# A change to a kernel

A Trainium2 kernel in raw Bass. Each change is traced through the code before it is run; then its result is given, and at the end why.

## The inputs

From the reference program:

~~~python
kernel_name = 'mk_vit_tower_d1_tok_img1024_r4_3bfeac'
~~~

The reference program's inputs, by name, type and shape:

~~~text
x: float32 [16, 4, 128, 256]
L0_tok_w1: float32 [32, 128]
L0_tok_b1: float32 [32]
L0_tok_w2: float32 [512, 32]
L0_tok_b2: float32 [512]
L0_attn_W_qkv: float32 [768, 256]
L0_attn_b_qkv: float32 [768]
L0_attn_W_o: float32 [256, 256]
L0_attn_b_o: float32 [256]
L0_ffn_gate_w: float32 [64, 256]
L0_ffn_gate_bias: float32 [64]
L0_ffn_eg_w: float32 [64, 128, 256]
L0_ffn_eu_w: float32 [64, 128, 256]
L0_ffn_ed_w: float32 [64, 256, 128]
L0_ffn_sg_w: float32 [256, 256]
L0_ffn_su_w: float32 [256, 256]
L0_ffn_sd_w: float32 [256, 256]
~~~

## The kernel

This version passes the check below. Parts that the changes do not touch are left out, as marked.

~~~python
import concourse.bass as bass
from concourse import mybir
from contextlib import ExitStack
F32 = mybir.dt.float32
BF16 = mybir.dt.bfloat16
I32 = mybir.dt.int32
ALU = mybir.AluOpType
ACT = mybir.ActivationFunctionType
AX = mybir.AxisListType.X
SP, PE, POOL = mybir.EngineType.SP, mybir.EngineType.PE, mybir.EngineType.Pool
SCALAR, VECTOR = mybir.EngineType.Activation, mybir.EngineType.DVE
P = 128
NB = 16
NG = 4
D = 256
KT = D // P
TOKENS = NB * P
HID = 32
HEADS, HD = 16, 16
GH = 4
NGRP = HEADS // GH
E, INTER, TOPK = 64, 128, 6
EG, TOPG = 8, 4
EPS = 1e-5
BIG = 3.0e38
NEG = -1.0e30
REGION = TOKENS + P
SLOTS = E * REGION
ROW = D + 2
W_AT, TO_AT = D, D + 1
NTILES = (TOKENS * TOPK - E) // P + E
U = 12
SURE = TOKENS * TOPK // P
G = 6
TURNS = -(-(NTILES - SURE) // G)
NT = SURE + TURNS * G
NTAB = NT + 2
RING = 8
NY = 4
NFIN = 6
NROW = 4
TAIL_AHEAD = 2
AT_ONCE = 3
DEAD = 20
NOWHERE = 1 << 30
WCOLS = KT * 2 * INTER + D
_at = 0
C_AT = {}
# ... lines 49 to 52 left out
C_COLS = _at
def wait(eng, sem, n):
    if not isinstance(n, int) or n > 0:
        eng.wait_ge(sem, n)
def build(nc, x, w1t, b1, w2t, b2, wqkv, bqkv, wo, bo, gate, gbias, sgu, sd, wexp, const, out):
    ds = bass.ds
    slots_dram = nc.dram_tensor("slot_rows", (SLOTS + DEAD * P, ROW), F32, kind="Internal").ap()
    y_dram = nc.dram_tensor("y_rows", (TOKENS * TOPK + NY * P, D), F32, kind="Internal").ap()
    with ExitStack() as ctx:
        def sb(name, shape, dt=F32):
            return ctx.enter_context(nc.sbuf_tensor(name, shape, dt))
        def psum(name, *banks):
            return ctx.enter_context(nc.psum_tensor(name, [P, *banks, 512], F32))
        def sem(name):
            return ctx.enter_context(nc.semaphore(name))
        const_sb = sb("const_sb", [P, C_COLS])
        def c(name, rows=P):
            at, n = C_AT[name]
            return const_sb[0:rows, at:at + n]
# ... lines 72 to 165 left out
        def row_of(img):
            n = img % NROW
            return row[:, n, :, :] if n < NROW - 2 else early_rows[:, n - NROW + 2, :, :]
# ... lines 169 to 176 left out
        at += 4 * 2 * D
        fin_sb = flat[:, at:at + NFIN * TOPK * D].rearrange("p (i k n) -> p i k n", k=TOPK, n=D)
        xt = probt[:, 0:2, 0:KT, :]
        silu, hm, ht = probt[:, 2:4, 0, :], probt[:, 2:4, 1, :], probt[:, 2:4, 2, :]
        ps_low = psum("ps_low", NGRP)
        ps = [ps_low[:, i, :] for i in range(NGRP)] + [psum(f"ps{i}")[:] for i in range(NGRP, 8)]
        psQ, psO, psA, psX, psC = ps[0:4], ps[4], ps[5], ps[6], ps[7]
        psS, psT = ps[0:2], ps[2:4]
        psG, psU, psD, psL = ps[0:2], ps[2:4], ps[4:6], ps[4:8]
        s = {}
        def S(name):
            if name not in s:
                s[name] = sem(name)
            return s[name]
        weights_in = {name: S(f"{name}_in") for name in ("w1", "b1", "w2", "b2", "wqkv", "bqkv", "wo", "bo", "gbias",
                                                         "gate", "sgu", "sd")}
        const_in = S("const_in")
        x_in = [S(f"x_in{i}") for i in range(7)]
        for name in ("consts_ready", "sum_act", "sum_dve", "tok_chain", "tok_hid", "tok_tanh",
                     "tok_h", "bv_spread", "bv_projected", "bias_joined", "tok_w", "tok_shift", "tok_exp",
                     "mix_chain", "ln1_done", "xn_transposed", "xnt_ready", "qk_done", "q_ready", "k_ready",
                     "qk_bias", "v_done", "v_ready", "scores_done", "shift_parts", "shift_ready", "shift_turned",
                     "shift_copied", "keyed_done", "exp_done", "pv_done", "ot_ready", "ot_turned", "c2_chain", "o_ready",
                     "o_transposed", "ont_ready", "bias_split", "bias_rows", "proj_done", "ln_chain", "x2_ready", "var_ready", "root_ready", "rooted", "rows_ready", "first_stats", "half_set",
                     "x2_transposed", "x2t_ready", "gate_done", "gate_tanh", "g_chain", "score_read", "sel_ready",
                     "pos_done", "key_read", "d_chain", "pool_step", "gu_done", "gu_silu", "sh_chain", "counted",
                     "shared_done", "h2_ready", "row_ready", "t_chain", "t_count", "t_cum", "t_past", "t_rows",
                     "tab_ready", "xt_done", "xt_ready",
                     "up_done", "silu_done", "h_ready", "h_turned", "ht_ready", "down_done", "pads_zero", "pads_ready", "y_ready",
                     "fin_half", "fin_two", "fin_pair", "fin_ready"):
            S(name)
        scattered = [S(f"scattered{i}") for i in range(NROW)]
        padded = S("padded")
        w_in = [S(f"w_in{q}") for q in range(U)]
        xt_in = [S(f"xt_in{q}") for q in range(U)]
        y_out = [S(f"y_out{a}") for a in range(NY)]
        stored = S("stored")
        fin_in = [S(f"fin_in{j}") for j in range(NFIN)]
        block = ctx.enter_context(nc.Block())
        def image_loop(eng, step, first, last):
            for b in range(first, last + 1):
                step(b, b % 2)
        PARTS = ((0, 1), (1, 4), (4, 8), (8, 12), (12, NB))
        PART_AT = {0: 2, 3: 3, 7: 4}
        ACT_SUMS = {-3: (0, 1, 2), -1: (4, 5), 0: (8,), 1: (9,), 2: (10, 11), 3: (12,), 4: (13,), 5: (14,), 6: (15,)}
        DVE_SUMS = {-3: (3,), -1: (6, 7)}
        def part_at(part):
            bank, col = ((psA, 0), (psX, 0), (psC, 0), (psC, E), (psC, E))[part]
            n = PARTS[part][1] - PARTS[part][0]
            return bank[0:HID, col:col + n], bank[:, col:col + NG * n]
        TABLES = 4
        MUL_AT = {2: 1, 8: 2, 13: 3}
        def has(b, lo=0, hi=NB - 1):
            return not isinstance(b, int) or lo <= b <= hi
        def tile_loop(eng, step, first, drain):
            for t in range(first, SURE):
                step(t)
            more = eng.value_load(more_turns[0:1, 0:1], min_val=0, max_val=TURNS)
            def turns(j):
                n = SURE + G * j
                if j == TURNS:
                    drain(n)
                    return
                with eng.If(more < j + 1):
                    drain(n)
                with eng.Else():
                    for t in range(n, n + G):
                        step(t)
                    turns(j + 1)
            turns(0)
        def loaded(src, engine, most):
            why = "the table's making bounds it for any counts"
            _, vals = nc.values_load_multi_w_load_instructions(src, engines=[engine], min_val=0, max_val=max(most),
                                                               skip_runtime_bounds_check_because=why)
            return [nc.s_assert_within(v, 0, m, skip_runtime_bounds_check_because=why)
                    for v, m in zip(vals, most)]
        @block.sync
        def _(sp):
            def load_image(j):
                sp.dma_start(x_sb[:, j, :, :], x[j].rearrange("g c d -> c g d")).then_inc(x_in[j], 16)
            load_image(0)
            sp.dma_start(w1_sb[:], w1t).then_inc(weights_in["w1"], 16)
            sp.dma_start(b1_sb[:], b1).then_inc(weights_in["b1"], 16)
            sp.dma_start(w2_sb[:], w2t).then_inc(weights_in["w2"], 16)
            sp.dma_start(b2_sb[:], b2).then_inc(weights_in["b2"], 16)
            load_image(1)
            sp.dma_start(const_sb[:], const).then_inc(const_in, 16)
            load_image(2)
            load_image(3)
            sp.dma_start(wqkv_sb[:], wqkv).then_inc(weights_in["wqkv"], 16)
            sp.dma_start(bqkv_sb[:], bqkv).then_inc(weights_in["bqkv"], 16)
            sp.dma_start(wo_sb[:], wo).then_inc(weights_in["wo"], 16)
# ... lines 269 to 283 left out
            def load_weights(t):
                u, uq = t + 1, (t + 1) % U
                at, slot, ex, fresh = loaded(tab_i[0:1, ds(u, 1), :].rearrange("p a b -> p (a b)"), SP,
                                             (SLOTS + (DEAD - 1) * P, RING - 1, E - 1, 1))
                wait(sp, S("down_done"), u - RING + 1)
                sp.dma_start(wring[:, ds(slot, 1), :], wexp[ds(ex, 1)].rearrange("a p d -> p a d"),
                             cond=fresh).then_inc(w_in[uq], 16)
                row_at[t] = at
            def load_tile(t):
                u, uq = t + 1, (t + 1) % U
                if t not in row_at:
                    load_weights(t)
                wait(sp, y_out[uq % NY], 16 * ((u - U) // NY + 1))
                sp.dma_start(xring[:, uq, :], slots_dram[ds(row_at.pop(t), P), :]).then_inc(xt_in[uq], 16)
            def load_rows(b):
                wait(sp, S("fin_ready"), b - NFIN + 1)
                sp.dma_start(fin_sb[:, b % NFIN, :, :].rearrange("p k d -> p (k d)"),
                             y_dram[b * P * TOPK:(b + 1) * P * TOPK, :].rearrange(
                                 "(p k) d -> p (k d)", k=TOPK)).then_inc(fin_in[b % NFIN], 16)
            def drain(n):
                sp.wait_ge(xt_in[n % U], 16 * (n // U + 1))
                sp.wait_ge(w_in[n % U], 16 * (n // U + 1))
                for a in range(NY):
                    sp.wait_ge(y_out[a], 16 * ((n - 1 - a) // NY + 1))
                for b in range(NFIN):
                    load_rows(b)
# ... lines 310 to 319 left out
        def _(pool):
# ... lines 321 to 325 left out
            def roots(lo, hi, n, to):
                nc.gpsimd.tensor_tensor(rs[:, to, lo:hi], rv[:, lo:hi], minus_half[:, lo:hi], ALU.pow).then_inc(
                    S("rooted"), 1)
                pool.wait_ge(S("rooted"), n)
                nc.gpsimd.tensor_tensor(mrs[:, to, lo:hi], nm[:, lo:hi], rs[:, to, lo:hi], ALU.mult).then_inc(
                    S("root_ready"), 1)
# ... lines 332 to 337 left out
            def split(ins, n):
                ins.then_inc(S("bias_split"), 1)
                pool.wait_ge(S("bias_split"), n)
# ... lines 341 to 351 left out
            def step(b, par):
                e = b - 3
                def scatter(choices):
                    for k in choices:
                        nc.gpsimd.indirect_dma_start(
                            out=slots_dram,
                            out_offset=bass.IndirectOffsetOnAxis(ap=slot_ix[:, e % NROW, k:k + 1], axis=0),
                            in_=row_of(e)[:, k, :], in_offset=None).then_inc(scattered[e % NROW], 16)
                ahead = TAIL_AHEAD if has(e) and b <= NB else 0
                if ahead:
                    pool.wait_ge(S("rows_ready"), e + 1)
                    pool.wait_ge(S("row_ready"), e + 1)
                    scatter(range(ahead))
                if -2 < b <= NB:
                    pool.wait_ge(S("var_ready"), 2 * b + 8)
                    wait(pool, S("ln1_done"), min(b + 2, NB))
                    wait(pool, S("rows_ready"), b - 2)
                    roots(0 if has(b + 3) else 1, 2 if has(b - 1) else 1, b + 4, par)
                if has(e):
                    pool.wait_ge(S("rows_ready"), e + 1)
                    pool.wait_ge(S("row_ready"), e + 1)
                    pool.sem_inc(S("pool_step"), 1)
                    scatter(range(ahead, TOPK))
# ... lines 375 to 392 left out
        def _(act):
            summed = [0]
            def sum_image(b):
                act.wait_ge(x_in[min(b, 3 + b // 4)], 16)
                if summed[0]:
                    act.wait_ge(S("sum_act"), summed[0])
                summed[0] += 1
                nc.scalar.activation(junk, x_sb[:, b, :, :].rearrange("p g d -> p (g d)"), ACT.Identity,
                                     accum_out=xsum[:, b:b + 1]).then_inc(S("sum_act"), 1)
            def mixing_tanh(part):
                lo, hi = PARTS[part]
                act.wait_ge(S("tok_hid"), 2 * part + 1)
                nc.scalar.activation(gel[:, 3, lo:hi], gel[:, 2, lo:hi], ACT.Tanh, scale=0.7978845608028654).then_inc(
                    S("tok_tanh"), 1)
            def mixing_exp(part):
                lo, hi = PARTS[part]
                act.wait_ge(S("tok_shift"), part + 1)
                nc.scalar.activation(wexpd[:, lo:hi, :], wshift[:, lo:hi, :], ACT.Exp).then_inc(S("tok_exp"), 1)
            sum_image(0)
            mixing_tanh(0)
            sum_image(1)
            mixing_exp(0)
            sum_image(2)
            def shared_silu(j):
                for m in range(2):
                    act.wait_ge(S("gu_done"), 4 * j + m + 1)
                    wait(act, S("sh_chain"), 2 * (j - 1) + m + 1)
                    nc.scalar.activation(sth[:, m, :], psG[m][:], ACT.Silu).then_inc(S("gu_silu"), 1)
            def step(b, par):
                a, v, cc, d, q = b + 2, b + 1, b - 1, b - 2, 1 - par
                def exp(g):
                    act.wait_ge(S("keyed_done"), b + 1)
                    wait(act, S("pv_done"), NGRP * (b - 1) + g + 1)
                    nc.scalar.activation(probt[:, g].rearrange("p a k -> p (a k)"), psQ[g][:], ACT.Exp).then_inc(
                        S("exp_done"), 1)
                def keys(m):
                    for half in range(2):
                        last = nc.scalar.activation(kpair[:, par, m, half, :], psA[:, (2 + m) * P:(3 + m) * P],
                                                    ACT.Identity, bias=bk_half[:, m, half:half + 1],
                                                    scale=c("half")[:, half:half + 1])
                    last.then_inc(S("k_ready"), 1)
                def queries(m):
                    nc.scalar.activation(qt[:, par, m, :], psA[:, m * P:(m + 1) * P], ACT.Identity,
                                         bias=bq_small[:, m:m + 1], scale=HD ** -0.5).then_inc(S("q_ready"), 1)
                if has(d):
                    act.wait_ge(S("root_ready"), b + 3)
                    wait(act, scattered[d % NROW], 16 * TOPK * (d // NROW))
                    nc.scalar.activation(row_of(d)[:, 0, 0:D], h_all[:, d, :], ACT.Identity, bias=mrs[:, q, 1:2],
                                         scale=rs[:, q, 1:2]).then_inc(S("x2_ready"), 1)
                if has(a) and a >= 2:
                    act.wait_ge(S("root_ready"), b + 3)
                    wait(act, S("xn_transposed"), a - 1)
                    nc.scalar.activation(xn[:, par, :], h_all[:, a, :], ACT.Identity, bias=mrs[:, q, 0:1],
                                         scale=rs[:, q, 0:1]).then_inc(S("ln1_done"), 1)
                for img in ACT_SUMS.get(b, ()):
                    sum_image(img)
                if b > 1 and b - 1 in PART_AT:
                    mixing_exp(PART_AT[b - 1])
                if has(v):
                    act.wait_ge(S("v_done"), v + 1)
                    wait(act, S("pv_done"), NGRP * (v - 1))
                    nc.scalar.copy(vaug[:, q, :, 0:HD], psA[:, 0:D].rearrange("p (h d) -> p h d", d=HD)).then_inc(
                        S("v_ready"), 1)
                if has(cc):
                    act.wait_ge(S("o_transposed"), cc + 1)
                    wait(act, S("proj_done"), cc)
                    nc.scalar.copy(ont[:].rearrange("p a k -> p (a k)"), psC[:, 0:D]).then_inc(S("ont_ready"), 1)
                if has(d):
                    act.wait_ge(S("x2_transposed"), d + 1)
                    nc.scalar.copy(x2t_all[:, d, :], psX[:, 0:D]).then_inc(S("x2t_ready"), 1)
                if has(b):
                    act.wait_ge(S("shift_turned"), b + 1)
                    wait(act, S("keyed_done"), b)
                    nc.scalar.copy(shift_t[:], psO[:, 0:P]).then_inc(S("shift_copied"), 1)
                if has(a):
                    act.wait_ge(S("xn_transposed"), a + 1)
                    wait(act, S("v_done"), a - 1)
                    nc.scalar.copy(xnt[:, par].rearrange("p a k -> p (a k)"), psA[:, 0:D]).then_inc(
                        S("xnt_ready"), 1)
                if b == -2:
                    mixing_tanh(1)
                    mixing_exp(1)
                if has(d):
                    act.wait_ge(S("gate_done"), d + 1)
                    wait(act, S("score_read"), d)
                    nc.scalar.activation(gth[:], psX[:, 0:E], ACT.Tanh, scale=0.5).then_inc(S("gate_tanh"), 1)
                    nc.scalar.activation(row_of(d)[:, 1:TOPK, 0:D],
                                         h_all[:, d, :].unsqueeze(1).to_broadcast([P, TOPK - 1, D]),
                                         ACT.Identity, bias=mrs[:, q, 1:2], scale=rs[:, q, 1:2]).then_inc(
                        S("rows_ready"), 1)
                if b in PART_AT:
                    mixing_tanh(PART_AT[b])
                if has(b):
                    for g in range(NGRP):
                        exp(g)
                if has(a):
                    if b == -2:
                        act.wait_ge(S("qk_bias"), 2)
                    act.wait_ge(S("qk_done"), a + 1)
                    wait(act, S("keyed_done"), a - 1)
                    for m in range(2):
                        queries(m)
                    for m in range(2):
                        keys(m)
                if has(b):
                    act.wait_ge(S("pv_done"), NGRP * (b + 1))
                    wait(act, S("ot_turned"), b)
                    nc.scalar.copy(ot_sb[:].rearrange("p a k -> p (a k)"), psO[:]).then_inc(S("ot_ready"), 1)
                if b == 0:
                    mixing_exp(2)
                if isinstance(b, int) and b == NB + 1:
                    shared_silu(0)
            image_loop(act, step, -2, NB + 1)
            act.wait_ge(S("tab_ready"), TABLES)
            nc.scalar.activation(silu[:, 0, :], silu[:, 1, :], ACT.Silu)
            def turned(v):
                act.wait_ge(S("h_turned"), v + 1)
                wait(act, S("down_done"), v - 1)
                nc.scalar.copy(ht[:, v % 2, :], ps[4 + v % 2][:, 0:P]).then_inc(S("ht_ready"), 1)
            def tile_step(t):
                u = t + 1
                act.wait_ge(S("xt_done"), u + 1)
                wait(act, S("up_done"), u - 1)
                nc.scalar.copy(xt[:, u % 2].rearrange("p a k -> p (a k)"), psT[u % 2][:, 0:D]).then_inc(
                    S("xt_ready"), 1)
                if t >= 0:
                    act.wait_ge(S("up_done"), t + 1)
                    wait(act, S("h_ready"), t - 1)
                    nc.scalar.activation(silu[:, t % 2, :], psS[t % 2][:, 0:INTER], ACT.Silu).then_inc(
                        S("silu_done"), 1)
                if t >= 1:
                    turned(t - 1)
            tile_loop(act, tile_step, -1, lambda n: turned(n - 1))
            for j in range(1, 4):
                shared_silu(j)
            for b in range(NB):
                act.wait_ge(S("fin_ready"), b + 1)
                act.dma_start(out[b * P:(b + 1) * P, :], h_all[:, b, :]).then_inc(stored, 16)
            act.wait_ge(stored, 16 * NB)
        @block.vector
        def _(dve):
            tok = [0]
            def link(ins, chain, base, count):
                count[0] += 1
                ins.then_inc(S(chain), 1)
                dve.wait_ge(S(chain), base + count[0])
            def start(chain):
                dve.sem_clear(S(chain))
                return [0]
# ... lines 542 to 553 left out
            def sum_image(b):
                dve.wait_ge(x_in[min(b, 3 + b // 4)], 16)
                nc.vector.reduce_sum(xsum[:, b:b + 1], x_sb[:, b, :, :].rearrange("p g d -> p (g d)"),
                                     axis=AX).then_inc(S("sum_dve"), 1)
            def lk(ins):
                link(ins, "tok_chain", 0, tok)
            def hidden(part):
                lo, hi = PARTS[part]
                at = part_at(part)[0]
                dve.wait_ge(weights_in["b1"], 16)
                dve.wait_ge(S("tok_h"), part + 1)
                g = [gel[:, k, lo:hi] for k in range(5)]
                lk(nc.vector.tensor_scalar(g[0], at, 1.0 / D, b1_sb[:, 0:1], ALU.mult, ALU.add))
                lk(nc.vector.tensor_tensor(g[1], g[0], g[0], ALU.mult))
                lk(nc.vector.tensor_scalar(g[1], g[1], 0.044715, 1.0, ALU.mult, ALU.add))
                nc.vector.tensor_tensor(g[2], g[0], g[1], ALU.mult).then_inc(S("tok_hid"), 1)
            def constants():
                dve.wait_ge(const_in, 16)
# ... lines 572 to 575 left out
                nc.vector.tensor_copy(before_b[:], c("before"))
                nc.vector.tensor_copy(base_b[:], c("ebase"))
                nc.vector.tensor_copy(upto_b[:], c("upto", E)).then_inc(S("consts_ready"), 1)
            def gelu(part):
                lo, hi = PARTS[part]
                g = [gel[:, k, lo:hi] for k in range(5)]
                dve.wait_ge(S("tok_tanh"), part + 1)
                nc.vector.scalar_tensor_tensor(out=g[4], in0=g[3], scalar=1.0, in1=g[0],
                                               op0=ALU.add, op1=ALU.mult).then_inc(S("tok_hid"), 1)
            def shift(part):
                lo, hi = PARTS[part]
                n, at = hi - lo, part_at(part)[1]
                dve.wait_ge(S("tok_w"), part + 1)
                dve.wait_ge(weights_in["b2"], 16)
                lk(nc.vector.scalar_tensor_tensor(
                    out=wtok[:, lo:hi, :], in0=at.rearrange("p (g b) -> p b g", g=NG), scalar=0.5,
                    in1=b2_sb[:].unsqueeze(1).to_broadcast([P, n, NG]), op0=ALU.mult, op1=ALU.add))
                lk(nc.vector.tensor_reduce(wsm[:, 0, lo:hi], wtok[:, lo:hi, :], axis=AX, op=ALU.max))
                nc.vector.tensor_tensor(wshift[:, lo:hi, :], wtok[:, lo:hi, :],
                                        wsm[:, 0, lo:hi].unsqueeze(2).to_broadcast([P, n, NG]),
                                        ALU.subtract).then_inc(S("tok_shift"), 1)
            def weights(part):
                lo, hi = PARTS[part]
                n = hi - lo
                dve.wait_ge(S("tok_exp"), part + 1)
                lk(nc.vector.tensor_reduce(wsm[:, 1, lo:hi], wexpd[:, lo:hi, :], axis=AX, op=ALU.add))
                lk(nc.vector.reciprocal(wsm[:, 2, lo:hi], wsm[:, 1, lo:hi]))
                lk(nc.vector.tensor_tensor(wtok[:, lo:hi, :], wexpd[:, lo:hi, :],
                                           wsm[:, 2, lo:hi].unsqueeze(2).to_broadcast([P, n, NG]), ALU.mult))
            hidden(0)
            gelu(0)
            shift(0)
            constants()
            weights(0)
            def image(t, img):
                return t[:, ds(img, 1), :].rearrange("p a d -> p (a d)")
# ... lines 612 to 622 left out
            def apply(src, dst, which):
                return nc.vector.tensor_scalar(dst, src, mv[:, which, 0:1], rs[:, 1, which:which + 1],
                                               ALU.subtract, ALU.mult)
            def terms(lo, hi):
                nc.vector.tensor_scalar(rv[:, lo:hi], mv[:, lo:hi, 1], EPS, None, ALU.add).then_inc(S("var_ready"), 1)
                nc.vector.tensor_scalar(nm[:, lo:hi], mv[:, lo:hi, 0], -1.0, None, ALU.mult).then_inc(
                    S("var_ready"), 1)
            def nmax_of(b, half):
                dve.wait_ge(S("scores_done"), b + 1)
                two = slice(2 * half, 2 * half + 2)
                nc.vector.tensor_reduce(nmax[:, two, :], ps_low[:, two, :].rearrange("p g (a k) -> p g a k", a=GH),
                                        axis=AX, op=ALU.max, negate=True).then_inc(S("shift_parts"), 1)
            def shift_of(b, part):
                dve.wait_ge(S("shift_parts"), 3 * b + 2 + part)
                if part == 0:
                    wait(dve, S("shift_turned"), b)
                    nc.vector.tensor_copy(shift_b[:, :, 0:GH], nmax[:]).then_inc(S("shift_parts"), 1)
                else:
                    nc.vector.tensor_tensor(shift_b[:, :, GH:2 * GH], nmax[:], shift_b[:, :, 0:GH],
                                            ALU.subtract).then_inc(S("shift_ready"), 1)
            o3 = psX[:].rearrange("p (h d) -> p h d", d=2 * HD)
            def den_of(cc):
                dve.wait_ge(S("ot_turned"), cc + 1)
                nc.vector.reciprocal(rden[:], o3[:, :, HD:HD + 1].rearrange("p h o -> p (h o)")).then_inc(
                    S("c2_chain"), 1)
            def normalise(cc):
                dve.wait_ge(S("c2_chain"), cc + 1)
                wait(dve, S("o_transposed"), cc)
                nc.vector.tensor_tensor(o_sb[:].rearrange("p (h d) -> p h d", d=HD), o3[:, :, 0:HD],
                                        rden[:].unsqueeze(2).to_broadcast([P, HEADS, HD]), ALU.mult).then_inc(
                    S("o_ready"), 1)
            ROUTE = 11
            NEEDS = {2: 1, 3: 2, 4: 3, 5: 4, 6: 5, 7: 6, 8: 6, 9: 7, 10: 8}
# ... lines 656 to 667 left out
                def done(ins):
                    ins.then_inc(S("g_chain"), 1)
# ... lines 670 to 693 left out
            def destinations(d):
                dve.wait_ge(S("x2_ready"), d + 1)
                at = C_AT["dest"][0]
                nc.vector.tensor_copy(row_of(d)[:, :, TO_AT:TO_AT + 1].rearrange("p k o -> p (k o)").bitcast(I32),
                                      const_sb[:, ds(at + TOPK * d, TOPK)].bitcast(I32))
            def place(d, q, k):
                if k == 0:
                    dve.sem_clear(S("d_chain"))
                    dve.wait_ge(S("pos_done"), d + 1)
                    nc.vector.tensor_tensor(key[:], psC[:, 0:E], sel_b[:, q, :], ALU.mult).then_inc(S("key_read"), 1)
                elif k == 7:
                    nc.vector.tensor_tensor(selsum[:, 0:E], selsum[:, 0:E], sel_b[:, q, :], ALU.add).then_inc(
# ... lines 706 to 728 left out
            def shared_mul(j):
                for m in range(2):
                    dve.wait_ge(S("gu_silu"), 2 * j + m + 1)
                    dve.wait_ge(S("gu_done"), 4 * j + 3 + m)
                    wait(dve, S("shared_done"), 4 * (j - 1))
                    nc.vector.tensor_tensor(sht[:, j % 2, m, :], sth[:, m, :], psU[m][:], ALU.mult).then_inc(
                        S("sh_chain"), 1)
            def shared_out(j):
                for n in range(4):
                    hb = h_all[:, 4 * j + n, :]
                    dve.wait_ge(S("shared_done"), 4 * j + n + 1)
                    nc.vector.tensor_tensor(hb, hb, psD[n % 2][:, 0:D], ALU.add).then_inc(S("h2_ready"), 1)
            def step(b, par):
                a, v, cc, d, e, q = b + 3, b + 1, b - 1, b - 2, b - 3, 1 - par
                if b == 1:
                    weights(2)
                    dve.wait_ge(weights_in["gbias"], 16)
                    lk(nc.vector.tensor_scalar(gbias_half[:], gbias_sb[:], 0.5, None, ALU.add))
                lo, hi = 0 if has(a) else 1, 2 if has(cc) else 1
                ln = [0]
                def norm_step(ins):
                    ins.then_inc(S("ln_chain"), 1)
                    ln[0] += 1
                def aggregate():
                    at = ln[0]
                    dve.wait_ge(S("root_ready"), b + 3)
                    for w in range(lo, hi):
                        dve.wait_ge(S("ln_chain"), at)
                        norm_step(nc.vector.bn_aggr(mv[:, w, :], st[:, w, :]))
                def root_terms():
                    dve.wait_ge(S("ln_chain"), ln[0])
                    terms(lo, hi)
                def placed(k):
                    if has(e):
                        place(e, q, k)
                def routed(k):
                    if has(d):
                        route(d, par, k)
                def mixed(g):
                    if has(a):
                        mix(a, g)
                mixed(0)
                mixed(1)
                if has(b):
                    nmax_of(b, 0)
                if has(cc):
                    den_of(cc)
                placed(0)
                if has(e):
                    if b in PART_AT:
                        hidden(PART_AT[b])
                    if b - 1 in PART_AT:
                        shift(PART_AT[b - 1])
                if has(cc):
                    normalise(cc)
                if has(b):
                    nmax_of(b, 1)
                placed(1)
                if has(b):
                    shift_of(b, 0)
                    shift_of(b, 1)
                placed(3)
                mixed(2)
                placed(2)
                placed(4)
                mixed(3)
                if b == -1:
                    for img in DVE_SUMS[-1]:
                        sum_image(img)
                if b == 0:
                    hidden(2)
                placed(5)
                if hi > lo:
                    dve.sem_clear(S("ln_chain"))
                if has(cc):
                    dve.wait_ge(S("proj_done"), cc + 1)
                    norm_step(nc.vector.tensor_tensor(image(h_all, cc), image(h_all, cc), psC[:, D:2 * D], ALU.add))
                placed(6)
                if has(d):
                    destinations(d)
                if has(cc):
                    dve.wait_ge(S("ln_chain"), 1)
                    norm_step(nc.vector.bn_stats(st[:, 1, :], image(h_all, cc)))
                placed(7)
                for k in range(0, 6):
                    routed(k)
                if has(a):
                    dve.wait_ge(S("mix_chain"), NG)
                    norm_step(nc.vector.bn_stats(st[:, 0, :], image(h_all, a)))
                routed(6)
                if hi > lo:
                    aggregate()
                routed(7)
                if hi > lo:
                    root_terms()
                for k in range(8, ROUTE):
                    routed(k)
                if b in PART_AT:
                    gelu(PART_AT[b])
                if b == 0:
                    shift(2)
                if b > 1 and b - 1 in PART_AT:
                    weights(PART_AT[b - 1])
            def first_norm(n):
                mix(n, 0)
                for g in range(1, NG):
                    mix(n, g)
                dve.wait_ge(S("mix_chain"), NG)
                nc.vector.bn_stats(st[:, n, :], image(h_all, n)).then_inc(S("ln_chain"), 1)
                dve.wait_ge(S("ln_chain"), n + 1)
                nc.vector.bn_aggr(mv[:, n, :], st[:, n, :]).then_inc(S("first_stats"), 1)
                dve.wait_ge(S("first_stats"), n + 1)
                terms(n, n + 1)
            def first_apply(n):
                dve.wait_ge(S("root_ready"), n + 1)
                apply(image(h_all, n), xn[:, n, :], n).then_inc(S("ln1_done"), 1)
            first_norm(0)
            for img in DVE_SUMS[-3]:
                sum_image(img)
            first_apply(0)
            hidden(1)
            dve.wait_ge(weights_in["bqkv"], 16)
            nc.vector.tensor_scalar(bq_small[:], bqkv_sb[:, 0:2], HD ** -0.5, None, ALU.mult).then_inc(S("qk_bias"), 1)
            nc.vector.tensor_tensor(bk_half[:], bqkv_sb[:, 2:4].unsqueeze(2).to_broadcast([P, 2, 2]),
                                    c("half").unsqueeze(1).to_broadcast([P, 2, 2]), ALU.mult).then_inc(S("qk_bias"), 1)
            gelu(1)
            nc.vector.tensor_copy(bv_wide[:], bqkv_sb[:, 4:6].unsqueeze(2).to_broadcast([P, KT, P])).then_inc(
                S("bv_spread"), 1)
            shift(1)
            weights(1)
            first_norm(1)
            first_apply(1)
            dve.wait_ge(weights_in["bo"], 16)
            dve.wait_ge(S("bv_projected"), 1)
            nc.vector.tensor_tensor(bo_sb[:], bo_sb[:], psC[:, 0:D], ALU.add).then_inc(S("bias_joined"), 1)
            image_loop(dve, step, -1, NB + 2)
            tn = [0]
            def lt(ins):
                link(ins, "t_chain", 0, tn)
            dve.wait_ge(S("t_count"), 1)
            nc.vector.tensor_copy(n_f[:], psX[0:E, 0:1])
            nc.vector.tensor_copy(n_first[:], psX[0:1, E:E + 1])
            lt(nc.vector.tensor_scalar(cnt_i[:, 0:1], psX[0:E, 0:1], float(P - 1), None, ALU.add))
            lt(nc.vector.tensor_single_scalar(cnt_i[:, 1:2], cnt_i[:, 0:1], 7, ALU.arith_shift_right))
            lt(nc.vector.tensor_copy(nt_f[:, 1:2], cnt_i[:, 1:2]))
            nc.vector.tensor_scalar(nt_f[:, 2:3], nt_f[:, 1:2], 0.0, None, ALU.is_gt)
            nc.vector.tensor_tensor(nt_f[:, 3:4], psX[0:E, 1:2], n_f[:], ALU.subtract)
            nc.vector.tensor_copy(nt_b[:], nt_f[:, 1:2]).then_inc(S("t_rows"), 1)
            dve.wait_ge(S("t_cum"), 1)
            lt(nc.vector.tensor_copy(cum[:], psX[0:E, 0:1]))
            nc.vector.tensor_scalar(past[:], c("tile", E), cum[:, 0:1], None, ALU.is_ge).then_inc(S("t_rows"), 1)
            dve.wait_ge(S("t_past"), 1)
            ex, before, rank = (psX[0:1, k * NTAB:(k + 1) * NTAB] for k in range(3))
            lt(nc.vector.tensor_tensor(tab[:, 1, :], c("tile", 1), before, ALU.subtract))
            lt(nc.vector.tensor_scalar(tab[:, 1, :], tab[:, 1, :], float(P), None, ALU.mult))
            lt(nc.vector.scalar_tensor_tensor(out=tab[:, 4, :], in0=psC[0:1, 0:NTAB], scalar=n_first[:, 0:1],
                                              in1=tab[:, 1, :], op0=ALU.add, op1=ALU.subtract))
            lt(nc.vector.scalar_tensor_tensor(out=tab[:, 2, :], in0=ex, scalar=float(REGION), in1=tab[:, 4, :],
# ... lines 887 to 894 left out
            nc.vector.tensor_tensor(tab_i[:, :, 3], tabf[:, 1:NTAB + 1], tabf[:, 0:NTAB],
                                    ALU.not_equal).then_inc(S("tab_ready"), 1)
            lt(nc.vector.tensor_scalar(live[:], psX[0:1, SURE:NTAB:G][:, 0:TURNS + 1], float(E), None, ALU.is_lt))
            lt(nc.vector.reduce_sum(live[:, 0:1], live[:, 0:TURNS], axis=AX))
            nc.vector.tensor_copy(more_turns[:], live[:, 0:1]).then_inc(S("tab_ready"), 1)
# ... lines 900 to 902 left out
            def weigh(v):
                a = v % NY
                dve.wait_ge(S("down_done"), v + 1)
                wait(dve, y_out[a], 16 * (v // NY))
                nc.vector.tensor_scalar(y[:, a, :], ps[6 + v % 2][:, 0:D], xring[:, v % U, W_AT:W_AT + 1], None,
                                        ALU.mult).then_inc(S("y_ready"), 1)
            def tile_step(t):
                dve.wait_ge(xt_in[t % U], 16 * (t // U) + 16)
                dve.wait_ge(S("silu_done"), t + 1)
                wait(dve, S("h_turned"), t - 1)
                nc.vector.tensor_tensor(hm[:, t % 2, :], silu[:, t % 2, :], psS[t % 2][:, INTER:2 * INTER],
                                        ALU.mult).then_inc(S("h_ready"), 1)
                if t >= 2:
                    weigh(t - 2)
            def drain(n):
                weigh(n - 2)
                weigh(n - 1)
# ... lines 920 to 945 left out
        def _(pe):
            def mm(*a, **k):
                return nc.tensor.matmul(*a, **k)
            def both(dst, lhs, rhs):
                for k in range(KT):
                    last = mm(dst, lhs(k), rhs(k), start=k == 0, stop=k == KT - 1)
                return last
            def mixing_in(part):
                lo, hi = PARTS[part]
                at = part_at(part)[0]
                pe.wait_ge(weights_in["w1"], 16)
                for name, sums in (("sum_act", ACT_SUMS), ("sum_dve", DVE_SUMS)):
                    pe.wait_ge(S(name), sum(img < hi for part_of in sums.values() for img in part_of))
                mm(at, w1_sb[:], xsum[:, lo:hi], start=True, stop=True).then_inc(S("tok_h"), 1)
            def mixing_out(part):
                lo, hi = PARTS[part]
                n, at = hi - lo, part_at(part)[1]
                pe.wait_ge(weights_in["w2"], 16)
                pe.wait_ge(S("tok_hid"), 2 * part + 2)
                for g in range(NG):
                    last = mm(at[:, g * n:(g + 1) * n], w2_sb[:, g, :], gel[:, 4, lo:hi], start=True, stop=True)
                last.then_inc(S("tok_w"), 1)
            mixing_in(0)
            mixing_out(0)
            mixing_in(1)
            pe.wait_ge(S("consts_ready"), 1)
            def shared_up(j, m):
                pe.wait_ge(S("x2t_ready"), 4 * j + 4)
                x4 = x2t_all[:, 4 * j:4 * j + 4, :]
                both((psG + psU)[m][:], lambda k: sgu_sb[:, k, m * P:(m + 1) * P],
                     lambda k: x4[:, :, k * P:(k + 1) * P]).then_inc(S("gu_done"), 1)
            def shared_down(j):
                pe.wait_ge(S("sh_chain"), 2 * j + 2)
                for n in range(4):
                    wait(pe, S("h2_ready"), 4 * j + n - 1)
                    both(psD[n % 2][:, 0:D], lambda k: sht[:, j % 2, k, n * P:(n + 1) * P],
                         lambda k: sd_sb[:, k, :]).then_inc(S("shared_done"), 1)
            FIRST_CHUNK = {(NB, 2): 0, (NB, 3): 1, (NB + 1, 2): 2, (NB + 2, 1): 3}
            def shared_between(b, k):
                part = FIRST_CHUNK.get((b, k)) if isinstance(b, int) else None
                if part is not None:
                    shared_up(0, part)
            def step(b, par):
# ... lines 989 to 1012 left out
                def turn_shift():
                    pe.wait_ge(S("shift_ready"), b + 1)
                    wait(pe, S("ot_ready"), b)
                    mm(psO[:, 0:P], shift_b[:].rearrange("p g n -> p (g n)"), ident_b[:], start=True,
                       stop=True).then_inc(S("shift_turned"), 1)
                def keyed():
                    pe.wait_ge(S("shift_copied"), b + 1)
                    for j in range(GH):
                        m, half = j // 2, j % 2
                        for g in range(NGRP):
                            at = 32 * g
                            mm(psQ[g][:, j * P:(j + 1) * P], kpair[at:at + 32, par, m, half, :],
                               qt[at:at + 32, par, m, :], start=j == 0, stop=False)
                    for j in range(GH):
                        for g in range(NGRP):
                            at = 32 * g
                            mm(psQ[g][:, j * P:(j + 1) * P], pick_b[at:at + 32, j, :], shift_t[at:at + 32, :],
                               start=False, stop=False)
                    for r in range(3, -1, -1):
                        for g in range(NGRP):
                            at, n = 32 * g, 32 * r + 32
                            last = mm(psQ[g][32 * r:32 * r + 32, :].rearrange("p (a k) -> p a k", a=GH)[:, :, 0:n],
                                      ident_b[at:at + 32, at:at + 32],
                                      tri_tb[at:at + 32, P - n:P].unsqueeze(1).to_broadcast([32, GH, n]),
                                      start=False, stop=True)
                    last.then_inc(S("keyed_done"), 1)
                def pv(g):
                    pe.wait_ge(S("exp_done"), NGRP * b + g + 1)
                    if g == 0:
                        pe.wait_ge(S("v_ready"), b + 1)
                    for j in range(GH):
                        last = mm(psO[32 * j:32 * j + 32, g * P:(g + 1) * P], vaug[:, par, 2 * g + j % 2 + 8 * (j // 2), :],
                                  probt[:, g, j, :], start=True, stop=True)
                    last.then_inc(S("pv_done"), 1)
                def two(dst, src, done):
                    for k in range(KT):
                        last = nc.tensor.transpose(dst[:, k * P:(k + 1) * P], src[:, k * P:(k + 1) * P], ident)
                    last.then_inc(S(done), 1)
                def project():
                    for m in (2, 3, 0, 1):
                        last = both(psA[:, m * P:(m + 1) * P], lambda k: wqkv_sb[:, k, m * P:(m + 1) * P],
                                    lambda k: xnt[:, par, k, :])
                    last.then_inc(S("qk_done"), 1)
                if has(b):
                    scores()
                if has(cc):
                    pe.wait_ge(S("ot_ready"), cc + 1)
                    wait(pe, S("gate_tanh"), cc - 1)
                    for g in range(NGRP):
                        last = nc.tensor.transpose(psX[:, g * P:(g + 1) * P], ot_sb[:, g, :], ident)
                    last.then_inc(S("ot_turned"), 1)
                if has(e):
                    pe.wait_ge(S("sel_ready"), e + 1)
                    wait(pe, S("counted"), e)
                    if b in PART_AT:
                        mixing_in(PART_AT[b])
                    if b - 1 in PART_AT:
                        mixing_out(PART_AT[b - 1])
                    mm(psC[:, 0:E], before_b[:], sel_b[:, q, :], start=True, stop=False)
                    mm(psC[:, 0:E], ones_b[:], base_b[:], start=False, stop=False)
                    mm(psC[:, 0:E], ones_b[:], selsum[:, 0:E], start=False, stop=True).then_inc(S("pos_done"), 1)
                shared_between(b, 0)
                if has(v):
                    pe.wait_ge(S("k_ready"), 2 * v + 2)
                    pe.wait_ge(S("q_ready"), 2 * v + 2)
                    both(psA[:, 0:D], lambda k: xnt[:, q, k, :], lambda k: wqkv_sb[:, k, 2 * D:3 * D]).then_inc(
                        S("v_done"), 1)
                if has(cc):
                    pe.wait_ge(S("o_ready"), cc + 1)
                    wait(pe, S("key_read"), e + 1)
                    if has(e) and b in PART_AT:
                        pe.wait_ge(S("tok_hid"), 2 * PART_AT[b] + 1)
                    if has(e) and b - 1 in PART_AT:
                        pe.wait_ge(S("tok_shift"), PART_AT[b - 1] + 1)
                    two(psC, o_sb, "o_transposed")
                if has(d):
                    pe.wait_ge(S("x2_ready"), d + 1)
                    wait(pe, S("o_ready"), min(cc + 1, NB))
                    two(psX, row_of(d)[:, 0, :], "x2_transposed")
                if has(a):
                    pe.wait_ge(S("ln1_done"), a + 1)
                    wait(pe, S("v_ready"), a)
                    two(psA, xn[:, par, :], "xn_transposed")
                shared_between(b, 1)
                if b == -2:
                    mixing_out(1)
                    pe.wait_ge(weights_in["wqkv"], 16)
                if b == 0:
                    mixing_in(2)
                if has(cc):
                    pe.wait_ge(S("ont_ready"), cc + 1)
                    wait(pe, S("x2_ready"), cc)
                    if cc == 0:
                        pe.wait_ge(S("bias_rows"), 1)
                    mm(psC[:, D:2 * D], ones_b[:], bo_rows[:], start=True, stop=False)
                    for k in range(KT):
                        last = mm(psC[:, D:2 * D], ont[:, k, :], wo_sb[:, k, :], start=False, stop=k == KT - 1)
                    last.then_inc(S("proj_done"), 1)
                if has(b):
                    turn_shift()
                if has(d):
                    pe.wait_ge(S("x2t_ready"), d + 1)
                    both(psX[:, 0:E], lambda k: x2t_all[:, d, k * P:(k + 1) * P], lambda k: gate_sb[:, k, :]).then_inc(
                        S("gate_done"), 1)
                if has(b):
                    keyed()
                if has(a):
                    pe.wait_ge(S("xnt_ready"), a + 1)
                    project()
                if b == 0:
                    mixing_out(2)
                shared_between(b, 2)
                if has(b):
                    for g in range(NGRP):
                        pv(g)
                shared_between(b, 3)
                if b == -2:
                    pe.wait_ge(S("bv_spread"), 1)
                    pe.wait_ge(weights_in["wo"], 16)
                    both(psC[:, 0:D], lambda k: bv_wide[:, k, :], lambda k: wo_sb[:, k, :]).then_inc(
                        S("bv_projected"), 1)
            image_loop(pe, step, -2, NB + 2)
            pe.wait_ge(S("counted"), NB)
            pe.wait_ge(S("key_read"), NB)
            mm(psX[0:E, 0:1], selsum[:, 0:E], ones_b[:, 0:1], start=True, stop=True)
            mm(psX[0:E, 1:2], selsum[:, 1:E + 1], ones_b[:, 0:1], start=True, stop=True)
            mm(psX[0:1, E:2 * E], ones_b[:, 0:1], selsum[:, 0:E], start=True, stop=True).then_inc(S("t_count"), 1)
            pe.wait_ge(S("t_rows"), 1)
            mm(psX[0:E, 0:1], upto_b[:], nt_b[:], start=True, stop=True).then_inc(S("t_cum"), 1)
            pe.wait_ge(S("t_rows"), 2)
            for k in range(3):
                mm(psX[0:1, k * NTAB:(k + 1) * NTAB], nt_f[:, k:k + 1], past[:], start=True, stop=True)
            mm(psC[0:1, 0:NTAB], nt_f[:, 3:4], past[:], start=True, stop=True).then_inc(S("t_past"), 1)
            shared_down(0)
            pe.wait_ge(S("tab_ready"), TABLES)
            pe.wait_ge(S("h2_ready"), 4)
            slots = {}
            def read_slot(t):
                slots[t], = loaded(slot_i[0:1, t + 2:t + 3], PE, (RING - 1,))
            def turn_h(v):
                pe.wait_ge(S("h_ready"), v + 1)
                wait(pe, S("ht_ready"), v - 1)
                nc.tensor.transpose(ps[4 + v % 2][:, 0:P], hm[:, v % 2, :], ident).then_inc(S("h_turned"), 1)
            def down(v):
                pe.wait_ge(S("ht_ready"), v + 1)
                wait(pe, S("y_ready"), v - 1)
                mm(ps[6 + v % 2][:, 0:D], ht[:, v % 2, :], wring[:, ds(slots[v], 1), KT * 2 * INTER:WCOLS],
                   start=True, stop=True).then_inc(S("down_done"), 1)
            def tile_step(t):
                u, uq = t + 1, (t + 1) % U
                pe.wait_ge(xt_in[uq], 16 * (u // U) + 16)
                wait(pe, S("xt_ready"), u - 1)
                for k in range(KT):
                    last = nc.tensor.transpose(psT[u % 2][:, k * P:(k + 1) * P], xring[:, uq, k * P:(k + 1) * P],
                                               ident)
                last.then_inc(S("xt_done"), 1)
                if t < 0:
# ... lines 1170 to 1182 left out
            def drain(n):
                turn_h(n - 1)
                down(n - 2)
                down(n - 1)
                pe.wait_ge(S("y_ready"), n)
                pe.wait_ge(S("xt_ready"), n + 1)
            tile_loop(pe, tile_step, -1, drain)
            def late_up(j, m):
                if j > 1:
                    if m < 2:
                        pe.wait_ge(S("gu_silu"), 2 * (j - 1) + m + 1)
                    else:
                        pe.wait_ge(S("sh_chain"), 2 * (j - 1) + m - 1)
                both((psG + psU)[m][:], lambda k: sgu_sb[:, k, m * P:(m + 1) * P],
                     lambda k: x2t_all[:, 4 * j:4 * j + 4, k * P:(k + 1) * P]).then_inc(S("gu_done"), 1)
# ... lines 1198 to 1218 left out
_ARGS = ("x", "w1t", "b1", "w2t", "b2", "wqkv", "bqkv", "wo", "bo", "gate", "gbias", "sgu", "sd", "wexp",
         "const")
def kernel(x, L0_tok_w1, L0_tok_b1, L0_tok_w2, L0_tok_b2, L0_attn_W_qkv, L0_attn_b_qkv, L0_attn_W_o, L0_attn_b_o,
# ... lines 1222 to 1226 left out
    def rows(w):
        w = np.asarray(w)
        return np.ascontiguousarray(w.T.reshape(KT, P, w.shape[0]).transpose(1, 0, 2))
    const = np.zeros((P, C_COLS), np.float32)
    def put(name, v):
        at, n = C_AT[name]
        const[:, at:at + n] = v
# ... lines 1234 to 1270 left out
    aps = [nc.dram_tensor(n, arrays[n].shape, mybir.dt.from_np(arrays[n].dtype), kind="ExternalInput").ap()
           for n in _ARGS]
    out = nc.dram_tensor("out", (TOKENS, D), F32, kind="ExternalOutput").ap()
# ... lines 1274 to 1277 left out
~~~

## The check

Each version is built for the chip and then run in the instruction-level simulator with its race detector on. The run must end, and the outputs must be finite and agree with the reference within bounds. A version can fail by a data race, a semaphore race, a deadlock, NaN or inf, wrong values, a read of memory that it has not written, or a refusal by the build. The simulator fills memory that was never written with NaN and refuses most reads of bytes that still belong to an earlier tile.

## Change 1, to the kernel above

~~~diff
--- before.py
+++ after.py
@@ -218,10 +218,10 @@
                 step(b, b % 2)
         PARTS = ((0, 1), (1, 4), (4, 8), (8, 12), (12, NB))
         PART_AT = {0: 2, 3: 3, 7: 4}
-        ACT_SUMS = {-3: (0, 1, 2), -1: (4, 5), 0: (8,), 1: (9,), 2: (10, 11), 3: (12,), 4: (13,), 5: (14,), 6: (15,)}
+        ACT_SUMS = {-3: (0, 1, 2), -1: (4, 5), 0: (8, 9), 1: (10,), 2: (11,), 3: (12,), 4: (13,), 5: (14,), 6: (15,)}
         DVE_SUMS = {-3: (3,), -1: (6, 7)}
         def part_at(part):
-            bank, col = ((psA, 0), (psX, 0), (psC, 0), (psC, E), (psC, E))[part]
+            bank, col = ((psA, 0), (psX, 0), (psC, 0), (psA, D), (psA, D))[part]
             n = PARTS[part][1] - PARTS[part][0]
             return bank[0:HID, col:col + n], bank[:, col:col + NG * n]
         TABLES = 4
@@ -446,8 +446,6 @@
                                          scale=rs[:, q, 0:1]).then_inc(S("ln1_done"), 1)
                 for img in ACT_SUMS.get(b, ()):
                     sum_image(img)
-                if b > 1 and b - 1 in PART_AT:
-                    mixing_exp(PART_AT[b - 1])
                 if has(v):
                     act.wait_ge(S("v_done"), v + 1)
                     wait(act, S("pv_done"), NGRP * (v - 1))
@@ -482,6 +480,8 @@
                         S("rows_ready"), 1)
                 if b in PART_AT:
                     mixing_tanh(PART_AT[b])
+                if b > 1 and b - 1 in PART_AT:
+                    mixing_exp(PART_AT[b - 1])
                 if has(b):
                     for g in range(NGRP):
                         exp(g)
@@ -774,11 +774,6 @@
                 if has(cc):
                     den_of(cc)
                 placed(0)
-                if has(e):
-                    if b in PART_AT:
-                        hidden(PART_AT[b])
-                    if b - 1 in PART_AT:
-                        shift(PART_AT[b - 1])
                 if has(cc):
                     normalise(cc)
                 if has(b):
@@ -795,8 +790,10 @@
                 if b == -1:
                     for img in DVE_SUMS[-1]:
                         sum_image(img)
-                if b == 0:
-                    hidden(2)
+                if b in PART_AT:
+                    hidden(PART_AT[b])
+                if b > 1 and b - 1 in PART_AT:
+                    shift(PART_AT[b - 1])
                 placed(5)
                 if hi > lo:
                     dve.sem_clear(S("ln_chain"))
@@ -1064,10 +1061,6 @@
                 if has(e):
                     pe.wait_ge(S("sel_ready"), e + 1)
                     wait(pe, S("counted"), e)
-                    if b in PART_AT:
-                        mixing_in(PART_AT[b])
-                    if b - 1 in PART_AT:
-                        mixing_out(PART_AT[b - 1])
                     mm(psC[:, 0:E], before_b[:], sel_b[:, q, :], start=True, stop=False)
                     mm(psC[:, 0:E], ones_b[:], base_b[:], start=False, stop=False)
                     mm(psC[:, 0:E], ones_b[:], selsum[:, 0:E], start=False, stop=True).then_inc(S("pos_done"), 1)
@@ -1077,13 +1070,13 @@
                     pe.wait_ge(S("q_ready"), 2 * v + 2)
                     both(psA[:, 0:D], lambda k: xnt[:, q, k, :], lambda k: wqkv_sb[:, k, 2 * D:3 * D]).then_inc(
                         S("v_done"), 1)
+                if has(e) and b in PART_AT:
+                    mixing_in(PART_AT[b])
+                if has(e) and b - 1 in PART_AT:
+                    mixing_out(PART_AT[b - 1])
                 if has(cc):
                     pe.wait_ge(S("o_ready"), cc + 1)
                     wait(pe, S("key_read"), e + 1)
-                    if has(e) and b in PART_AT:
-                        pe.wait_ge(S("tok_hid"), 2 * PART_AT[b] + 1)
-                    if has(e) and b - 1 in PART_AT:
-                        pe.wait_ge(S("tok_shift"), PART_AT[b - 1] + 1)
                     two(psC, o_sb, "o_transposed")
                 if has(d):
                     pe.wait_ge(S("x2_ready"), d + 1)
@@ -1118,6 +1111,10 @@
                     keyed()
                 if has(a):
                     pe.wait_ge(S("xnt_ready"), a + 1)
+                    if has(e) and b in PART_AT:
+                        pe.wait_ge(S("tok_hid"), 2 * PART_AT[b] + 1)
+                    if has(e) and b - 1 in PART_AT:
+                        pe.wait_ge(S("tok_shift"), PART_AT[b - 1] + 1)
                     project()
                 if b == 0:
                     mixing_out(2)
~~~

### Trace

1. Hunks in order.
- `ACT_SUMS`: image 9 moves to step 0, image 10 to step 1, step 2 keeps 11. Touches `xsum`, `sum_act`.
- `part_at`: parts 3 and 4 move from `psC` column E=64 to `psA` column D=256.
- ScalarE: `mixing_exp(PART_AT[b-1])` moves from before the `vaug` copy to after `mixing_tanh`. Touches `tok_shift`, `tok_exp`.
- VectorE: `hidden` and `shift` move from after `placed(0)` to before `placed(5)`; `hidden(2)` at b=0 comes through `PART_AT`.
- TensorE: `mixing_in`/`mixing_out` move from the `has(e)` block to after the `v_done` matmuls.
- TensorE: the `tok_hid`/`tok_shift` waits move from before `two(psC, o_sb, ...)` to before `project()`.

2. When each part runs. `PART_AT = {0: 2, 3: 3, 7: 4}`; on VectorE e=b-3, and the TensorE definitions (lines 989 to 1012) are left out. With e=b-3, `mixing_in(3)` runs at b=3, `mixing_out(3)` at b=4, `mixing_in(4)` at b=7, `mixing_out(4)` at b=8. VectorE: `hidden` at b=0,3,7; `shift` at b=4,8, since `b > 1` excludes b=1 and `shift(2)` stays at b=0. Each part is still run once and in order, so `tok_h`, `tok_w`, `tok_shift`, `tok_exp` keep their values.

3. Sums. `mixing_in` waits for the count of images below `hi`. Part 2 (hi=8): ScalarE images 0,1,2,4,5, count 5. Part 3 (hi=12): add 8,9,10,11, count 9, reached in step 2. Part 4: 13, reached in step 6. The order of images is unchanged and each `sum_image` waits for the previous one and for `x_in[min(b, 3+b//4)]`; image 9 uses `x_in[5]`, as image 8 does. Closed.

4. Shapes. n=4: `psA[0:32, 256:260]` and `psA[:, 256:272]`, inside the 512 columns of the bank. TensorE writes it, VectorE reads it as its single PSUM input. Legal.

5. Is `psA[:, 256:...]` free when `mixing_in(3)` writes it? `project()` of step 2 (a=4) put keys in `psA[:, 256:512]` and ScalarE `keys(m)` reads them. At b=3, v=4, TensorE has passed `pe.wait_ge(S("k_ready"), 2 * v + 2)` = 10 and `q_ready` 10, the last reads of image 4. Those reads are complete.

6. Does `project()` overwrite the mixing result early? At b=3 it waits `tok_hid >= 7`, which `hidden(3)` gives at its last instruction, after the linked read of `at`. At b=4 it waits `tok_shift >= 4`, given after the linked read in `shift(3)`. At b=7, `tok_hid >= 9`; at b=8, `tok_shift >= 5`, with a=10 in range. The bytes are protected.

7. Bank sharing, TensorE write against ScalarE read. Step b=3 on TensorE: `both(psA[:, 0:D], ...).then_inc(S("v_done"), 1)` brings `v_done` to 5. ScalarE then passes `act.wait_ge(S("v_done"), v + 1)` and copies `psA[:, 0:D]` into `vaug`, all 128 partitions. The next TensorE instruction is now `mm(at, w1_sb[:], xsum[:, lo:hi], start=True, stop=True)` into `psA[0:32, 256:260]`. Its waits are `weights_in["w1"]`, `sum_act >= 9` and `sum_dve >= 3`, all met by step 2. Is there a wait on `v_ready`? The only one is `wait(pe, S("v_ready"), a)` before `two(psA, xn...)`, later in the step. The ScalarE copy waits on `v_done` and `pv_done`, not on `tok_h`. Neither instruction waits for the other; both are released by the same `v_done` increment. The Trainium skill, "PSUM — Partial Sum Buffer", states that two engines on one bank and 32-partition quadrant collide even at disjoint columns. Quadrant 0 of `psA` is shared. This is an unordered pair at b=3.

8. The same place at b=4. `mixing_out(3)` waits `tok_hid >= 8` from `gelu(3)` at the end of VectorE step 3, then writes `psA[:, 256:272]` on all four quadrants, right after `v_done` reaches 6. The `vaug` copy of step 4 follows that increment, and `tok_hid` 8 carries no order with it. Again unordered, and again at b=7 and b=8.

9. VectorE read against the other users of `psA`. `hidden(3)` reads `psA[0:32, 256:260]` after `tok_h >= 4`, placed after `mixed(3)`. Before it in VectorE step 3 stand waits on `scores_done`, `ot_turned`, `pos_done`, `o_transposed` (value cc=2) and `shift_turned` (value 3, from TensorE step 2). Meanwhile TensorE runs `two(psA, xn[:, par, :], "xn_transposed")` after `ln1_done` and `v_ready`, and ScalarE copies `psA[:, 0:D]` into `xnt` after `xn_transposed` and `v_done`. None of these waits on `tok_hid`; that wait now stands just before `project()`. The bodies of `place` and `mix` are partly left out, so their waits cannot be counted. On the printed lines `hidden(3)` and `shift(3)` are unordered against the transposes and both ScalarE copies in the same bank.

10. Comparison with the earlier layout. In `psC` the mixing matmul stood between `counted` and `pos_done`, VectorE read after `placed(0)`, and `two(psC, ...)` waited on `tok_hid`/`tok_shift`, with the ScalarE `ont` copy behind `o_transposed`. The bank had one engine at a time. Removing those waits is harmless for `psC` at b=3,4,7,8, which parts 3 and 4 no longer use; part 2 at b=0 keeps its positions.

11. Written bits. `mixing_in` with `start=True` clears the bits of `psA`, not its data. The v group ended with `stop` before it, matmuls complete in program order per the Trainium skill, "TensorE: Matmul & The Clock Gate", and `project()` starts each group afresh. No accumulation is broken.

12. Deadlock? b=3: `project()` waits for `hidden(3)`, which needs `tok_h` 4 and earlier VectorE waits (`scores_done` 4, `ot_turned` 3, `pos_done` 1, `o_transposed` 2, `shift_turned` 3), all given by TensorE before `project()`. `mixing_tanh(3)` on ScalarE needs `tok_hid` 7; `hidden(3)` needs nothing later from ScalarE. b=4: `mixing_out(3)` needs `gelu(3)`, at the end of VectorE step 3, whose waits `proj_done`, `x2_ready`, `root_ready` come from step 3 or before. `mixing_exp(3)` at b=4 needs `shift(3)`, mid VectorE step 4; `weights(3)` at its end needs `tok_exp` 4, and the ScalarE lines before it need `gate_done`, `shift_turned`, `xn_transposed`, which depend on mid-step VectorE work only. No cycle in the printed lines.

13. Does `weights(3)` still precede its use? It stays at the end of step 4; `mix` of image 8 is at b=5. Unchanged.

14. Weighing. Counts, byte-level reuse and progress close in steps 2 to 6 and 10 to 13. The bank of `psA` does not: at b=3 the matmul of `mixing_in(3)` and the ScalarE `vaug` copy share quadrant 0 with no semaphore between them, on every schedule, and step 9 adds further pairs. The forecast is a PSUM bank conflict reported as a data race, first at step b=3.

Verdict before the run: it fails with a data race (chance of passing: 10 in 100).

### Result

The version failed with a data race.

~~~text
PsumBankConflict: PSUM bank conflict (core 0): Activation READ(ps5) and the earlier PE WRITE(ps5) both use PSUM bank 5, partitions 0-31, and nothing orders them: the earlier instruction is PE instruction #398 and engine Activation is only synchronized with PE instructions through #397.
Prior Instruction I-12983 :  PE Matmult wait:S[sum_dve]>=3 out=[dt.float32@ps5_set+256:[[512, 32], [1, 4]]] in=[dt.float32@xsum_set+8:[[16, 128], [1, 4]], dt.float32@w1_sb_set:[[32, 128], [1, 32]]] start_tensor_calc=True stop_tensor_calc=True tile_size=(128, 32) tile_position=(0, 0)  update:S[tok_h]++1
Current Instruction I-7400 : ACT TensorCopy wait:S[pv_done]>=12 out=[dt.float32@vaug_set:[[1024, 128], [32, 16], [1, 16]]] in=[dt.float32@ps5_set:[[512, 128], [1, 256]]]  update:S[v_ready]++1
~~~

## Trying a fix

Steps 7 to 9 found it: `ps5` is `psA`; PE #398, `tok_h`, is `mixing_in(3)`; ACT's `v_ready` copy is synchronized only through #397. Every mixing matmul and its VectorE read need one interval free of ScalarE: between `xnt_ready` and `project()`, where both guards already stand.

~~~diff
--- before.py
+++ after.py
@@ -1071,8 +1071,4 @@
                     both(psA[:, 0:D], lambda k: xnt[:, q, k, :], lambda k: wqkv_sb[:, k, 2 * D:3 * D]).then_inc(
                         S("v_done"), 1)
-                if has(e) and b in PART_AT:
-                    mixing_in(PART_AT[b])
-                if has(e) and b - 1 in PART_AT:
-                    mixing_out(PART_AT[b - 1])
                 if has(cc):
                     pe.wait_ge(S("o_ready"), cc + 1)
@@ -1113,6 +1109,8 @@
                     pe.wait_ge(S("xnt_ready"), a + 1)
                     if has(e) and b in PART_AT:
+                        mixing_in(PART_AT[b])
                         pe.wait_ge(S("tok_hid"), 2 * PART_AT[b] + 1)
                     if has(e) and b - 1 in PART_AT:
+                        mixing_out(PART_AT[b - 1])
                         pe.wait_ge(S("tok_shift"), PART_AT[b - 1] + 1)
                     project()
~~~

Both ScalarE copies are finished by `xnt_ready`, and `queries` waits for `qk_done`, which follows the `tok_hid` or `tok_shift` guard. Thus the VectorE read has `psA` alone at steps 3, 4, 7 and 8. VectorE now waits for a later PE point, but `shift_ready`, `key_read` and `o_ready` come earlier in its step, so no printed wait closes a cycle. Left-out waits in `mix` and `place` are the remaining risk. Chance of passing: 88 in 100.

The patched version passed the check.

The run confirms the new order in the simulator; the patched version was not run on a chip. The patch cures the fault: spare columns of `psA`, the new `ACT_SUMS` and the moved VectorE reads all stay. It gives up the place right after `v_done`, and TensorE now waits out VectorE's read directly between the mixing matmul and `project()`. "Every mixing matmul" holds for parts 3 and 4 only.

## Why change 1 failed

The rule that decides the case is in the Trainium skill, "PSUM — Partial Sum Buffer": two engines must be ordered per bank and 32-partition quadrant, even at disjoint columns.

In the original kernel the next printed TensorE write to `psA` after the `v_done` matmuls was `two(psA, ...)`, behind `wait(pe, S("v_ready"), a)`, so the `vaug` copy had ended.

On a chip, an overlap in time raises `PSUM_COLLISION`, status 1004, and can corrupt the read, per that page (not run).

The trace in hindsight. Step 7 decided it and named the reported pair.

Step 7 is false in "The only one is `wait(pe, S("v_ready"), a)`": `pv(0)` also waits `v_ready >= b + 1`, which gives 3 in step 2 and 4 later in step 3, short of the 5 needed, so the finding stands. Its clause "both are released by the same `v_done` increment" is true of the ScalarE copy only: the matmul waits on no `v_done` and simply follows in TensorE's program order. Step 11, "clears the bits of `psA`": `mixing_in` writes 32 partitions and clears quadrant 0 only.

Steps 2, 5 to 9 and 12, and the fix too, assumed the left-out TensorE indices; the message agrees at b=3. Steps 9 and 12 rested on partly left-out `place` and `mix`. The pairs of steps 8 and 9 were never reported by a run of their own. The patched version ended without a deadlock; the absence of one in the failing version, step 12, was not shown by its run.

To carry over. When a small matmul output moves into spare columns of a PSUM bank already in use, list every TensorE, ScalarE and VectorE access to that bank and quadrant, and find what orders each against the new write and its reader wherever the two are on different engines, or are TensorE writes from different row tiles of one tiling mode. Free columns do not make the bank free.
